# A change to a kernel

A Trainium2 kernel in raw Bass. Each change is traced through the code before it is run; then its result is given, and at the end why.

## The inputs

From the reference program:

~~~python
kernel_name = 'mk_xattn_ffn_d2_seqx_r8_5a8808'
~~~

The reference program's inputs, by name, type and shape:

~~~text
x: float32 [32, 128, 128]
ctx_1024: float32 [32, 128, 128]
L0_xattn_W_q: float32 [128, 128]
L0_xattn_W_k: float32 [128, 128]
L0_xattn_W_v: float32 [128, 128]
L0_xattn_W_o: float32 [128, 128]
L0_ffn_norm_w: float32 [128]
L0_ffn_wq: float32 [128, 2048]
L0_ffn_keys: float32 [8, 32, 2, 128]
L0_ffn_expert_down: float32 [1024, 128]
L0_ffn_expert_up: float32 [1024, 128]
L1_xattn_Wq: float32 [128, 128]
L1_xattn_bq: float32 [128]
L1_xattn_Wk: float32 [128, 128]
L1_xattn_bk: float32 [128]
L1_xattn_Wv: float32 [128, 128]
L1_xattn_bv: float32 [128]
L1_xattn_Wo: float32 [128, 128]
L1_xattn_bo: float32 [128]
L1_ffn_rhs: float32 [128, 128]
~~~

## The kernel

This version passes the check below. Parts that the changes do not touch are left out, as marked.

~~~python
from contextlib import ExitStack
import concourse.bass as bass
from concourse import mybir
F32 = mybir.dt.float32
BF16 = mybir.dt.bfloat16
ALU = mybir.AluOpType
ACT = mybir.ActivationFunctionType
AX_X = mybir.AxisListType.X
P = 128
HEADS = 16
DK = P // HEADS
VW = DK + 1
GROUP = 4
GROUPS = HEADS // GROUP
STRIDES = (1, 2, 4, 8)
NK1 = [P // s for s in STRIDES]
OFF1 = [sum(NK1[:c]) for c in range(GROUP)]
W1 = sum(NK1)
EH = 8
NKEY = 32
TOP = 16
EXPERTS = NKEY * NKEY
EC = EXPERTS // P
PAIRS = [(0, 1, 16), (1, 1, 8), (2, 1, 5), (3, 1, 4), (4, 1, 3), (5, 3, 2), (8, 8, 1)]
NCAND = sum(a * b for _, a, b in PAIRS)
EPS = 1e-5
QMAX = 127.0
ROUND = 12582912.0
LOW = -3.0e38
SCALE = 1.0 / float(DK) ** 0.5
WQ0, WK0, WV0, WO0, WQ1, WK1, WV1, WO1 = range(8)
KEYS, SUBQ, DOWN, RHS = 8, 12, 28, 36
SLOTS = 37
C_ID, C_COS, C_SIN, C_MASK = 0, P, 3 * P, 5 * P
C_ALL = 5 * P + GROUP
def wait(eng, sem, value):
    if isinstance(value, int) and value <= 0:
        return
    eng.wait_ge(sem, value)
def hold(eng, sem, value, held):
    wait(eng, sem, value)
    eng.sem_inc(held, 1)
def build(nc, x, ctxt, wq0, wk0, wv0, wo0, norm_w, subq, keys, down, up,
          wq1, bq1, wk1, bk1, wv1, bv1, wo1, bo1, rhs, table, out):
    TILES = x.shape[0]
    with ExitStack() as stack:
        def sb(name, shape, dt=F32):
            return stack.enter_context(nc.sbuf_tensor(name, shape, dt))
        def bank(name, cols=512):
            return stack.enter_context(nc.psum_tensor(name, [P, cols], F32))
        def sem(name):
            return stack.enter_context(nc.semaphore(name))
        const = sb("const", [P, C_ALL])
        ident = const[:, C_ID:C_ID + P]
# ... lines 55 to 57 left out
        wt = sb("wt", [P, SLOTS, P])
# ... lines 59 to 109 left out
        NS = 4
        NW = 4
# ... lines 112 to 129 left out
        c_rec = sb("c_rec", [P, HEADS])
        c_o = sb("c_o", [P, P])
        c_ot = sb("c_ot", [P, P])
        c_x3 = sb("c_x3", [P, P])
        d_st = sb("d_st", [P, 6])
        d_mv = sb("d_mv", [P, 2])
        d_r = sb("d_r", [P, 3])
        d_y = sb("d_y", [P, P])
# ... lines 138 to 144 left out
        M0 = bank("M0")
        M1 = bank("M1")
        SC = bank("SC", 1024)
        PT = bank("PT")
        H = bank("H", 1024)
# ... lines 150 to 161 left out
        S = {n: sem(n) for n in names}
        block = stack.enter_context(nc.Block())
        def steps(eng, step):
            for s in range(5):
                step(s, True, s >= 1, s >= 2, s >= 3, s >= 4)
            with eng.Fori(5, TILES) as s:
                step(s, True, True, True, True, True)
            for s in range(TILES, TILES + 4):
                step(s, False, s < TILES + 1, s < TILES + 2, s < TILES + 3, True)
        @block.sync
        def _(sp):
            weights = [(raw[:, WQ0 + i, :], w) for i, w in enumerate((wq0, wk0, wv0, wo0, wq1, wk1, wv1, wo1))]
            weights += [
                (const[:, :], table),
                (raw[:, KEYS:KEYS + 4, :], keys.rearrange("h k p d -> (h k p) d").rearrange("(c r) d -> r c d", r=P)),
                (raw[:, SUBQ:SUBQ + 16, :], subq.rearrange("i (c d) -> i c d", d=P)),
                (raw[:, DOWN:DOWN + EC, :], down.rearrange("(c r) d -> r c d", r=P)),
                (up_sb[:, :, :], up.rearrange("(c r) d -> r c d", r=P)),
                (raw[:, RHS, :], rhs),
                (cols[:, 0:1], norm_w.rearrange("(p a) -> p a", a=1)),
                (cols[:, 1:2], bq1.rearrange("(p a) -> p a", a=1)),
                (cols[:, 2:3], bk1.rearrange("(p a) -> p a", a=1)),
                (cols[:, 3:4], bv1.rearrange("(p a) -> p a", a=1)),
                (bo_rep[:, :], bo1.rearrange("(a n) -> a n", a=1).to_broadcast([P, P])),
            ]
            for to, of in weights:
                sp.dma_start(to, of).then_inc(S["w_loaded"], 16)
            assert len(weights) * 16 == LOADED
            def load_ctx(to, t, arrived):
                for at, first, stride in ((0, 0, 8), (16, 4, 8), (32, 2, 4), (64, 1, 2)):
                    n = P // stride
                    sp.dma_start(to[at:at + n, :],
                                 ctxt[t, :, :].rearrange("(n s) d -> s n d", s=stride)[first]).then_inc(arrived, 16)
            def step(s, A, F, G, C, D):
                ta, tc, td = s, s - 3, s - 4
                if A:
                    wait(sp, S["a_xn_ready"], ta)
                    sp.dma_start(a_x[:, :], x[ta, :, :]).then_inc(S["a_xin"], 16)
                    wait(sp, S["t_tr"], s)
                    load_ctx(a_ctx, ta, S["a_ctxin"])
                if C:
                    wait(sp, S["t_tr"], s)
                    load_ctx(c_ctx, tc, S["c_ctxin"])
                if A:
                    wait(sp, S["x1_ready"], ta)
                    sp.dma_start(a_xres[:, :], x[ta, :, :]).then_inc(S["a_xresin"], 16)
                if D:
                    sp.wait_ge(S["d_out_ready"], td + 1)
                    sp.dma_start(out[td, :, :], d_out[:, :]).then_inc(S["stored"], 16)
            steps(sp, step)
            sp.wait_ge(S["stored"], 16 * TILES)
        @block.tensor
        def _(pe):
            pe.wait_ge(S["w_loaded"], LOADED)
            banks = [M0[:, :], M1[:, :], PT[:, :], B0[:, :]]
            for r in range(ROUNDS):
                wait(pe, S["tr_copied"], r - 3)
                n = min(4, SLOTS - 4 * r)
                for j in range(n):
                    last = pe.transpose(banks[r % 4][:, j * P:(j + 1) * P], raw[:, 4 * r + j, :], ident)
                last.then_inc(S["tr_done"], 1)
            pe.wait_ge(S["tr_copied"], ROUNDS)
            for hp in range(2 * EH):
                h, half = hp // 2, hp % 2
                k0 = (h % 2) * 2 * NKEY + half
                last = pe.matmul(SC[:, hp * NKEY:(hp + 1) * NKEY], wt[:, SUBQ + hp, :],
                                 wt[:, KEYS + h // 2, k0:k0 + 2 * NKEY - 1:2], start=True, stop=True)
            last.then_inc(S["sim_done"], 1)
            pe.wait_ge(S["w_ready"], 1)
            pe.matmul(SC[:, 512:512 + P], bv_rep[:, :], wt[:, WO1, :], start=True, stop=True).then_inc(S["bo_done"], 1)
            pe.wait_ge(S["rq_ready"], 1)
            pe.transpose(H[:, 0:P], rhs_r[:, :], ident)
            pe.transpose(H[:, P:2 * P], rhs_srep[:, :], ident).then_inc(S["rq_done"], 1)
            pe.wait_ge(S["setup_dve"], 1)
            pe.wait_ge(S["setup_pool"], 4)
            def step(s, A, F, G, C, D):
                ta, tf, tg, tc, td = s, s - 1, s - 2, s - 3, s - 4
                def expert_head(h, half):
                    if h == 0:
                        pe.wait_ge(S["b_gelu"], 2 * tg + half + 1)
                    pe.wait_ge(S["b_w_ready"], EH * tg + h + 1)
                    for c in range(EC // 2 * half, EC // 2 * (half + 1)):
                        last = pe.matmul(H[:, c * P:(c + 1) * P], b_w[:, h % NW, c * P:(c + 1) * P], ident,
                                         start=(h == 0 and c % 4 == 0), stop=(h == EH - 1), is_transpose=True,
                                         skip_group_check=True)
                    last.then_inc(S["b_wtr"], 1)
                def hid(half):
                    wait(pe, S["b_cg_ready"], 2 * tg - 1 + half)
                    for c in range(EC // 2 * half, EC // 2 * (half + 1)):
                        last = pe.matmul(H[:, c * P:(c + 1) * P], down_t[:, c, :], b_xst[:, :], start=True, stop=True)
                    last.then_inc(S["b_hid"], 1)
                def score(g):
                    if g == 0:
                        pe.wait_ge(S["a_kbd_ready"], ta + 1)
                        wait(pe, S["c_exp"], 2 * tc)
                    if g >= 2:
                        pe.wait_ge(S["a_exp"], GROUPS * ta + g - 1)
                    pe.matmul(SC[:, (g % 2) * 512:(g % 2) * 512 + 512], a_qkt[32 * g:32 * g + 32, 0:P],
                              a_kbd[32 * g:32 * g + 32, :, :], start=True, stop=True).then_inc(S["a_score"], 1)
                def weights(g):
                    pe.wait_ge(S["a_exp"], GROUPS * ta + g + 1)
                    if g:
                        pe.wait_ge(S["a_ptcopy"], GROUPS * ta + g)
                    else:
                        wait(pe, S["c_ptcopy"], 2 * tc)
                    for j in range(GROUP):
                        last = pe.transpose(PT[:, j * P:(j + 1) * P], a_p[:, g % 2, j * P:(j + 1) * P], ident)
                    last.then_inc(S["a_ptr"], 1)
                def weigh(g):
                    pe.wait_ge(S["a_ptcopy"], GROUPS * ta + g + 1)
                    if g == 0:
                        pe.wait_ge(S["a_vready"], ta + 1)
                    for j in range(GROUP):
                        h = GROUP * g + j
                        last = pe.matmul(M1[:, h * VW:(h + 1) * VW], a_pt[:, g % 2, j * P:(j + 1) * P], a_v[:, h, :],
                                         start=True, stop=True)
                    last.then_inc(S["a_pv"], 1)
                def ffn(half):
                    pe.wait_ge(S["b_cg_ready"], 2 * tg + half + 1)
                    if half == 0:
                        if C:
                            pe.wait_ge(S["c_qt_ready"], tc + 1)
                            pe.wait_ge(S["c_kbd_ready"], tc + 1)
                        if F:
                            pe.wait_ge(S["b_sim_ready"], tf + 1)
                    for c in range(EC // 2 * half, EC // 2 * (half + 1)):
                        last = pe.matmul(B0[:, 0:P], b_cg[:, c * P:(c + 1) * P], up_sb[:, c, :],
                                         start=(c == 0), stop=(c == EC - 1))
                    last.then_inc(S["b_ffn"], 1)
                def score1(g):
                    if g == 0:
                        pe.wait_ge(S["c_kbd_ready"], tc + 1)
                        pe.wait_ge(S["c_qt_ready"], tc + 1)
                    if g >= 2:
                        pe.wait_ge(S["c_score"], GROUPS * tc + g - 1)
                    elif A:
                        pe.wait_ge(S["a_exp"], GROUPS * ta + 3 + g)
                    sc = 512 * (g % 2) + W1 * (g // 2)
                    pe.matmul(SC[:, sc:sc + W1], c_qt[32 * g:32 * g + 32, :], c_kbd[32 * g:32 * g + 32, :],
                              start=True, stop=True).then_inc(S["c_score"], 1)
                def weights1(j):
                    pe.wait_ge(S["c_exp"], 2 * tc + j + 1)
                    if j:
                        pe.wait_ge(S["c_ptcopy"], 2 * tc + j)
                    elif A:
                        pe.wait_ge(S["a_ptcopy"], GROUPS * ta + GROUPS)
                    for i in range(4):
                        last = pe.transpose(PT[:, i * P:(i + 1) * P],
                                            c_p[:, 2 * j + i // 2, (i % 2) * P:(i % 2 + 1) * P], ident)
                    last.then_inc(S["c_ptr"], 1)
                def weigh1(j):
                    pe.wait_ge(S["c_ptcopy"], 2 * tc + j + 1)
                    if j == 0:
                        pe.wait_ge(S["c_v_ready"], tc + 1)
                        if A:
                            pe.wait_ge(S["x1_ready"], ta + 1)
                    for i in range(2):
                        g = 2 * j + i
                        o = g * GROUP * VW
                        pe.matmul(M1[:, o:o + VW], c_pt[:, j, 2 * i * P:(2 * i + 1) * P], c_va[:, g, :],
                                  start=True, stop=True)
                        last = pe.matmul(M1[:, o + VW:o + GROUP * VW], c_pt[:, j, (2 * i + 1) * P:(2 * i + 2) * P],
                                         c_vb[:, g, :, :], start=True, stop=True)
                    last.then_inc(S["c_pv"], 1)
                if G:
                    hid(0)
                    hid(1)
                    expert_head(0, 0)
                    expert_head(0, 1)
                if A or C:
                    wait(pe, S["d_d_ready"], td)
                    if A:
                        pe.wait_ge(S["a_xn_ready"], ta + 1)
                        pe.wait_ge(S["a_ctxin"], 64 * ta + 64)
                        pe.transpose(M0[:, 0:P], a_xn[:, :], ident)
                        last = pe.transpose(M0[:, P:2 * P], a_ctx[:, :], ident)
                    if C:
                        pe.wait_ge(S["c_xn_ready"], tc + 1)
                        pe.wait_ge(S["c_ctxin"], 64 * tc + 64)
                        pe.transpose(M0[:, 2 * P:3 * P], c_xn[:, :], ident)
                        last = pe.transpose(M0[:, 3 * P:4 * P], c_ctx[:, :], ident)
                    last.then_inc(S["t_tr"], 1)
                if F:
                    pe.wait_ge(S["b_xs_ready"], tf + 1)
                    wait(pe, S["x2_ready"], tg)
                    pe.transpose(B0[:, 0:P], b_xs[:, :], ident).then_inc(S["b_tr"], 1)
                if G:
                    expert_head(1, 0)
                    expert_head(1, 1)
                if A:
                    pe.wait_ge(S["xct_ready"], s + 1)
                    wait(pe, S["x3_ready"], tc)
                    for i, w in enumerate((wt[:, WQ0, :], wt[:, WK0, :], swapped[:, 0, :], swapped[:, 1, :])):
                        last = pe.matmul(M1[:, i * P:(i + 1) * P], w, xct[:, (i % 2) * P:(i % 2 + 1) * P],
                                         start=True, stop=True)
                    last.then_inc(S["a_proj"], 1)
                    if C:
                        pe.wait_ge(S["c_ctxc_ready"], tc + 1)
                    pe.matmul(M0[:, 0:P], xct[:, P:2 * P], wt[:, WV0, :], start=True, stop=True)\
                        .then_inc(S["a_vproj"], 1)
                if C:
                    pe.wait_ge(S["xct_ready"], s + 1)
                    pe.wait_ge(S["c_ctxc_ready"], tc + 1)
                    pe.matmul(M0[:, P:2 * P], xct[:, 3 * P:4 * P], wt[:, WV1, :], start=True, stop=True)
                    pe.matmul(M0[:, 2 * P:3 * P], c_ctxc[:, :], wt[:, WV1, :], start=True, stop=True)\
                        .then_inc(S["c_vproj"], 1)
                if F:
                    pe.wait_ge(S["b_xst_ready"], tf + 1)
                    pe.matmul(B0[:, :], b_xst[:, :], w_sim[:, :], start=True, stop=True).then_inc(S["b_simmm"], 1)
                if G:
                    expert_head(2, 0)
                    expert_head(2, 1)
                if A:
                    score(0)
                    score(1)
                if C:
                    if F:
                        pe.wait_ge(S["b_sim_ready"], tf + 1)
                    elif G:
                        pe.wait_ge(S["x2_ready"], tg)
                    pe.matmul(B0[:, 0:P], wt[:, WQ1, :], xct[:, 2 * P:3 * P], start=True, stop=True)
                    pe.matmul(B0[:, P:2 * P], wt[:, WK1, :], xct[:, 3 * P:4 * P], start=True, stop=True)\
                        .then_inc(S["c_qkproj"], 1)
                if G:
                    expert_head(3, 0)
                    expert_head(3, 1)
                if D:
# ... lines 389 to 391 left out
                    if C:
                        pe.wait_ge(S["c_v_ready"], tc + 1)
                    pe.transpose(M0[:, 0:P], d_yq[:, :], ident).then_inc(S["d_ytr"], 1)
                if A:
                    score(2)
                    weights(0)
                if D:
                    pe.wait_ge(S["d_yqt_ready"], td + 1)
                    pe.matmul(M0[:, P:2 * P], d_yqt[:, :], rhs_q[:, :], start=True, stop=True).then_inc(S["d_int"], 1)
                if A:
                    score(3)
# ... lines 403 to 427 left out
                if A:
                    pe.wait_ge(S["a_o_ready"], ta + 1)
                    if D:
                        pe.wait_ge(S["d_d_ready"], td + 1)
                    pe.transpose(M0[:, 0:P], a_o[:, :], ident).then_inc(S["a_otr"], 1)
                if G:
                    expert_head(7, 0)
                    expert_head(7, 1)
                if A:
                    pe.wait_ge(S["a_ot_ready"], ta + 1)
                    pe.matmul(M1[:, 2 * P:3 * P], a_ot[:, :], wt[:, WO0, :], start=True, stop=True)\
                        .then_inc(S["a_wo"], 1)
                if C:
                    weights1(0)
                if G:
                    ffn(0)
                    ffn(1)
                if C:
                    weigh1(0)
                    weights1(1)
                    weigh1(1)
                    pe.wait_ge(S["c_o_ready"], tc + 1)
                    if D:
                        pe.wait_ge(S["d_d_ready"], td + 1)
                    pe.transpose(M0[:, 0:P], c_o[:, :], ident).then_inc(S["c_otr"], 1)
                    pe.wait_ge(S["c_ot_ready"], tc + 1)
                    pe.matmul(M1[:, 2 * P:3 * P], c_ot[:, :], wt[:, WO1, :], start=True, stop=True)\
                        .then_inc(S["c_wo"], 1)
            steps(pe, step)
        @block.scalar
        def _(act):
            act.wait_ge(S["setup_pool"], 4)
            act.wait_ge(S["setup_dve"], 1)
            def copy(to, of):
                return act.activation(to, of, ACT.Copy)
            def normalise(to, src, factor, shift, ready, done, t):
                act.wait_ge(ready, t + 1)
                act.activation(to, src, ACT.Identity, bias=shift, scale=factor).then_inc(done, 1)
            def step(s, A, F, G, C, D):
                ta, tf, tg, tc, td = s, s - 1, s - 2, s - 3, s - 4
                def exps(g):
                    act.wait_ge(S["a_max"], GROUPS * ta + g + 1)
                    if g >= 2:
                        act.wait_ge(S["a_ptr"], GROUPS * ta + g - 1)
                    for j in range(GROUP):
                        h = GROUP * g + j
                        sc = (g % 2) * 512 + j * P
                        last = act.activation(a_p[:, g % 2, j * P:(j + 1) * P], SC[:, sc:sc + P], ACT.Exp,
                                              bias=a_nmax[:, h:h + 1])
                    last.then_inc(S["a_exp"], 1)
                def take(g):
                    act.wait_ge(S["a_ptr"], GROUPS * ta + g + 1)
                    copy(a_pt[:, g % 2, :], PT[:, :]).then_inc(S["a_ptcopy"], 1)
                def exps1(j):
                    if j == 0:
                        act.wait_ge(S["c_max"], tc + 1)
                    for i in range(2):
                        g = 2 * j + i
                        for c in range(GROUP):
                            sc = 512 * i + j * W1 + OFF1[c]
                            last = act.activation(c_p[:, g, OFF1[c]:OFF1[c] + NK1[c]], SC[:, sc:sc + NK1[c]],
                                                  ACT.Exp, bias=c_nmax[:, c, g:g + 1])
                    last.then_inc(S["c_exp"], 1)
                def take1(j):
                    act.wait_ge(S["c_ptr"], 2 * tc + j + 1)
                    copy(c_pt[:, j, :], PT[:, :]).then_inc(S["c_ptcopy"], 1)
                if A:
                    wait(act, S["t_tr"], s)
                    normalise(a_xn[:, :], a_x[:, :], a_r[:, 0:1], a_r[:, 2:3], S["a_shift"], S["a_xn_ready"], ta)
                if C:
                    wait(act, S["t_tr"], s)
                    normalise(c_xn[:, :], x2[:, :], c_r[:, 0:1], c_r[:, 2:3], S["c_shift"], S["c_xn_ready"], tc)
                if G:
                    wait(act, S["x2_ready"], tg)
                    copy(g_x1[:, :], f_x1[:, :]).then_inc(S["g_kept"], 1)
                if F:
                    act.wait_ge(S["x1_ready"], tf + 1)
                    if G:
                        act.wait_ge(S["g_kept"], tg + 1)
                    copy(f_x1[:, :], x1[:, :]).then_inc(S["f_kept"], 1)
                if G:
                    for half in range(2):
# ... lines 510 to 512 left out
                    act.activation(unused[:, :], neghalf[:, :], ACT.Exp)
                if A or C:
                    act.wait_ge(S["t_tr"], s + 1)
                    if A:
                        wait(act, S["a_vproj"], ta)
                    if C:
                        wait(act, S["c_qkproj"], tc)
                    lo, hi = (0 if A else 2 * P), (4 * P if C else 2 * P)
                    copy(xct[:, lo:hi], M0[:, lo:hi]).then_inc(S["xct_ready"], 1)
                if F:
                    wait(act, S["b_tr"], tf)
                    normalise(b_xs[:, :], x1[:, :], b_r[:, 5:6], b_r[:, 6:7], S["b_shift"], S["b_xs_ready"], tf)
                if D:
                    wait(act, S["d_yr_ready"], td)
                    normalise(d_y[:, :], c_x3[:, :], d_r[:, 0:1], d_r[:, 2:3], S["d_shift"], S["d_y_ready"], td)
                if C:
                    for at, n in ((0, 64), (64, 32), (96, 32)):
                        last = copy(c_ctxc[:, at:at + n], M0[:, 3 * P:3 * P + n])
                    last.then_inc(S["c_ctxc_ready"], 1)
                if F:
                    act.wait_ge(S["b_tr"], tf + 1)
                    copy(b_xst[:, :], B0[:, 0:P]).then_inc(S["b_xst_ready"], 1)
                if A:
                    act.wait_ge(S["a_vproj"], ta + 1)
                    if C:
                        act.wait_ge(S["c_vproj"], tc + 1)
                    copy(a_v[:, :, 0:DK], M0[:, 0:P].rearrange("p (h d) -> p h d", d=DK)).then_inc(S["a_vready"], 1)
                if C:
                    act.wait_ge(S["c_vproj"], tc + 1)
                    if A:
                        act.wait_ge(S["a_vproj"], ta + 1)
                    va = M0[:, P:2 * P].rearrange("p (g c d) -> p g c d", c=GROUP, d=DK)
                    vb = M0[:, 2 * P:3 * P].rearrange("p (g c d) -> p g c d", c=GROUP, d=DK)
                    copy(c_va[:, :, 0:DK], va[:, :, 0, :])
                    for i, (p0, p1) in enumerate(((0, 64), (64, 96), (96, 128))):
                        last = copy(c_vb[p0:p1, :, i, 0:DK], vb[p0:p1, :, i + 1, :])
                    last.then_inc(S["c_v_ready"], 1)
                if F:
                    act.wait_ge(S["b_simmm"], tf + 1)
                    wait(act, S["b_t2"], tf)
                    copy(b_sim[:, :, :], B0[:, :].rearrange("p (h k) -> p h k", k=NKEY)).then_inc(S["b_sim_ready"], 1)
                if C:
                    act.wait_ge(S["c_qkproj"], tc + 1)
                    wait(act, S["c_score"], GROUPS * tc)
                    for c in range(GROUP):
                        last = act.activation(c_kbd[:, OFF1[c]:OFF1[c] + NK1[c]], B0[:, P:P + NK1[c]], ACT.Identity,
                                              bias=bk_mask[:, c:c + 1], scale=hmask[:, c:c + 1])
                    last.then_inc(S["c_kbd_ready"], 1)
                    act.wait_ge(S["c_qkproj"], tc + 1)
                    wait(act, S["c_score"], GROUPS * tc)
                    act.activation(c_qt[:, :], B0[:, 0:P], ACT.Identity, bias=cols[:, 4:5], scale=SCALE)\
                        .then_inc(S["c_qt_ready"], 1)
                if A:
                    exps(0)
                    exps(1)
                if D:
                    act.wait_ge(S["d_ytr"], td + 1)
                    copy(d_yqt[:, :], M0[:, 0:P]).then_inc(S["d_yqt_ready"], 1)
                if A:
                    take(0)
                    exps(2)
                    take(1)
# ... lines 575 to 577 left out
                if F:
                    act.wait_ge(S["b_sim_ready"], tf + 1)
                    wait(act, S["b_sum_ready"], EH * tf)
                    copy(b_simg[:, :, :], b_sim[:, :, :]).then_inc(S["b_simg_ready"], 1)
                if A:
                    act.wait_ge(S["a_otr"], ta + 1)
                    copy(a_ot[:, :], M0[:, 0:P]).then_inc(S["a_ot_ready"], 1)
                if C:
                    exps1(0)
                    exps1(1)
                    take1(0)
                    take1(1)
                    act.wait_ge(S["c_otr"], tc + 1)
                    copy(c_ot[:, :], M0[:, 0:P]).then_inc(S["c_ot_ready"], 1)
            steps(act, step)
        @block.gpsimd
        def _(pool):
            pool.memset(neghalf[:, :], -0.5)
            pool.memset(a_v[:, :, DK:VW], 1.0)
            pool.memset(c_va[:, :, DK:VW], 1.0)
            pool.memset(c_vb[:, :, :, :], 0.0)
            pool.memset(c_p[:, :, W1:2 * P], 0.0).then_inc(S["setup_pool"], 1)
            pool.wait_ge(S["setup_pool"], 1)
            for i, (p0, p1) in enumerate(((0, 64), (64, 96), (96, 128))):
                pool.memset(c_vb[p0:p1, :, i, DK:VW], 1.0).then_inc(S["setup_pool"], 1)
                pool.wait_ge(S["setup_pool"], i + 2)
            pool.wait_ge(S["setup_dve"], 1)
            def add_eps(mv, r, aggr, eps, t):
                hold(pool, aggr, t + 1, S["pool_held"])
                pool.tensor_scalar(r[:, 1:2], mv[:, 1:2], EPS, None, ALU.add).then_inc(eps, 1)
            def inverse_root(r, eps, rstd, t):
                pool.wait_ge(eps, t + 1)
                pool.tensor_tensor(r[:, 0:1], r[:, 1:2], neghalf[:, :], ALU.pow).then_inc(rstd, 1)
            def mean_shift(mv, factor, shift, ready, done, t):
                hold(pool, ready, t + 1, S["pool_held"])
                pool.tensor_scalar(shift, mv[:, 0:1], factor, -1.0, ALU.mult, ALU.mult).then_inc(done, 1)
            def pair_sums(t, h):
                if h == 0:
                    pool.wait_ge(S["b_simg_ready"], t + 1)
                wait(pool, S["b_w_ready"], EH * t + h + 1 - NS)
                pool.tensor_tensor(
                    b_sum[:, h % NS, :].rearrange("p (i j) -> p i j", j=NKEY),
                    b_simg[:, 2 * h, :].unsqueeze(2).to_broadcast([P, NKEY, NKEY]),
                    b_simg[:, 2 * h + 1, :].unsqueeze(1).to_broadcast([P, NKEY, NKEY]),
                    ALU.add).then_inc(S["b_sum_ready"], 1)
            def step(s, A, F, G, C, D):
# ... lines 624 to 632 left out
                if F:
# ... lines 634 to 644 left out
                    pool.wait_ge(S["b_p5"], tf + 1)
                    pool.tensor_tensor(b_r[:, 5:6], b_r[:, 1:2], b_r[:, 4:5], ALU.mult).then_inc(S["b_p6"], 1)
                    mean_shift(b_mv, b_r[:, 5:6], b_r[:, 6:7], S["b_p6"], S["b_shift"], tf)
                if D:
# ... lines 649 to 651 left out
                if C:
                    wait(pool, S["x3_ready"], tc)
                    pool.tensor_tensor(c_x2[:, :], x2[:, :], attn_bias[:, :], ALU.add).then_inc(S["c_kept"], 1)
                if A:
                    pool.wait_ge(S["a_rope_ready"], ta + 1)
                    wait(pool, S["a_score"], GROUPS * ta)
                    pool.tensor_tensor(a_qkt[:, :], a_rope[:, 0:2 * P], a_rope[:, 2 * P:4 * P], ALU.add)\
                        .then_inc(S["a_qk_ready"], 1)
# ... lines 660 to 692 left out
                if D:
                    pool.wait_ge(S["d_d_ready"], td + 1)
                    wait(pool, S["stored"], 16 * td)
                    pool.tensor_tensor(d_out[:, :], d_d[:, :], c_x3[:, :], ALU.add).then_inc(S["d_out_ready"], 1)
            steps(pool, step)
        @block.vector
        def _(dve):
            dve.wait_ge(S["w_loaded"], LOADED)
            dve.tensor_scalar(cols[:, 4:5], cols[:, 1:2], SCALE, None, ALU.mult)
            dve.tensor_scalar(bk_mask[:, :], hmask, cols[:, 2:3], None, ALU.mult)
            dve.tensor_copy(bv_rep[:, :], cols[:, 3:4].to_broadcast([P, P])).then_inc(S["w_ready"], 1)
            banks = [M0[:, :], M1[:, :], PT[:, :], B0[:, :]]
            for r in range(ROUNDS):
# ... lines 706 to 720 left out
            dve.wait_ge(S["w_ready"], 3)
            dve.reciprocal(rhs_amax[:, 2:3], rhs_amax[:, 1:2]).then_inc(S["w_ready"], 1)
            dve.tensor_copy(rhs_srep[:, :], rhs_amax[:, 1:2].to_broadcast([P, P]))
            dve.wait_ge(S["w_ready"], 4)
# ... lines 725 to 730 left out
            dve.wait_ge(S["sim_done"], 1)
            dve.tensor_scalar(w_sim[:, :], SC[:, 0:512], cols[:, 0:1], None, ALU.mult)
            dve.wait_ge(S["bo_done"], 1)
            dve.tensor_tensor(attn_bias[:, :], SC[:, 512:512 + P], bo_rep[:, :], ALU.add)
# ... lines 735 to 738 left out
            def row_stats(src, st, stat):
                dve.bn_stats(st[:, :], src).then_inc(stat, 1)
            def mean_var(st, mv, stat, aggr, t):
                hold(dve, stat, t + 1, S["dve_held"])
                dve.bn_aggr(mv[:, :], st[:, :]).then_inc(aggr, 1)
            def step(s, A, F, G, C, D):
                ta, tf, tg, tc, td = s, s - 1, s - 2, s - 3, s - 4
                def expert_weights(h):
                    dve.wait_ge(S["b_sum_ready"], EH * tg + h + 1)
                    wait(dve, S["b_wtr"], 2 * (EH * tg + h + 1 - NW))
                    dve.scalar_tensor_tensor(b_w[:, h % NW, :], b_sum[:, h % NS, :], b_thr[:, h:h + 1],
                                             b_sum[:, h % NS, :], ALU.is_ge, ALU.mult).then_inc(S["b_w_ready"], 1)
                def weighted(half):
                    dve.wait_ge(S["b_wtr"], 2 * (EH * tg + EH) - 1 + half)
                    wait(dve, S["b_ffn"], 2 * tg - 1 + half)
                    lo, hi = half * 512, half * 512 + 512
                    dve.tensor_tensor(b_cg[:, lo:hi], H[:, lo:hi], b_g[:, lo:hi], ALU.mult).then_inc(S["b_cg_ready"], 1)
                def largest(g):
                    dve.wait_ge(S["a_score"], GROUPS * ta + g + 1)
                    dve.tensor_reduce(a_nmax[:, GROUP * g:GROUP * (g + 1)],
                                      SC[:, (g % 2) * 512:(g % 2) * 512 + 512].rearrange("p (h k) -> p h k", k=P),
                                      AX_X, ALU.max, negate=True).then_inc(S["a_max"], 1)
                if A:
                    dve.wait_ge(S["a_xin"], 16 * ta + 16)
# ... lines 763 to 766 left out
                    row_stats(x2[:, :], c_st, S["c_stat"])
                    mean_var(c_st, c_mv, S["c_stat"], S["c_aggr"], tc)
                if F:
                    dve.wait_ge(S["x1_ready"], tf + 1)
                    row_stats(x1[:, :], b_st, S["b_stat"])
                    mean_var(b_st, b_mv, S["b_stat"], S["b_aggr"], tf)
                if G:
                    expert_weights(0)
                if D:
                    dve.wait_ge(S["c_wo"], td + 1)
                    dve.wait_ge(S["c_kept"], td + 1)
                    wait(dve, S["d_out_ready"], td)
                    dve.tensor_tensor(c_x3[:, :], M1[:, 2 * P:3 * P], c_x2[:, :], ALU.add).then_inc(S["x3_ready"], 1)
                    dve.wait_ge(S["x3_ready"], td + 1)
                    row_stats(c_x3[:, :], d_st, S["d_stat"])
                    mean_var(d_st, d_mv, S["d_stat"], S["d_aggr"], td)
                if G:
                    expert_weights(1)
                    expert_weights(2)
                    expert_weights(3)
                if A:
                    dve.wait_ge(S["a_proj"], ta + 1)
                    wait(dve, S["a_qk_ready"], ta)
                    dve.tensor_tensor(a_rope[:, :], M1[:, :], rope_t, ALU.mult).then_inc(S["a_rope_ready"], 1)
                if D:
                    dve.wait_ge(S["d_y_ready"], td + 1)
                    dve.tensor_reduce(d_s[:, 0:1], d_y[:, :], AX_X, ALU.max, apply_absolute_value=True)\
                        .then_inc(S["d_s1"], 1)
                    dve.wait_ge(S["d_s1"], td + 1)
                    dve.tensor_scalar(d_s[:, 1:2], d_s[:, 0:1], 1e-12, 1.0 / QMAX, ALU.max, ALU.mult)\
                        .then_inc(S["d_s2"], 1)
                    dve.wait_ge(S["d_s2"], td + 1)
                    dve.reciprocal(d_s[:, 2:3], d_s[:, 1:2]).then_inc(S["d_s3"], 1)
                    dve.wait_ge(S["d_s3"], td + 1)
                    dve.tensor_scalar(d_yr[:, :], d_y[:, :], d_s[:, 2:3], ROUND, ALU.mult, ALU.add)\
                        .then_inc(S["d_yr_ready"], 1)
                    dve.wait_ge(S["d_yr_ready"], td + 1)
                    dve.tensor_scalar(d_yc[:, :], d_yr[:, :], ROUND, QMAX, ALU.subtract, ALU.min)\
                        .then_inc(S["d_yc_ready"], 1)
                    dve.wait_ge(S["d_yc_ready"], td + 1)
                    dve.tensor_scalar(d_yq[:, :], d_yc[:, :], -QMAX, None, ALU.max).then_inc(S["d_yq_ready"], 1)
                if G:
                    expert_weights(4)
                if A:
                    largest(0)
# ... lines 812 to 818 left out
                if G:
                    expert_weights(5)
                if A:
                    largest(2)
# ... lines 823 to 836 left out
                if D:
                    dve.wait_ge(S["d_int"], td + 1)
                    dve.scalar_tensor_tensor(d_d[:, :], M0[:, P:2 * P], d_s[:, 1:2], rhs_row[:, :], ALU.mult, ALU.mult)\
                        .then_inc(S["d_d_ready"], 1)
                if A:
                    dve.wait_ge(S["a_pv"], GROUPS * ta + GROUPS)
                    heads = M1[:, 0:HEADS * VW].rearrange("p (h d) -> p h d", d=VW)
                    dve.reciprocal(a_rec[:, :], heads[:, :, DK]).then_inc(S["a_rec_ready"], 1)
                    dve.wait_ge(S["a_rec_ready"], ta + 1)
                    dve.tensor_tensor(a_o[:, :].rearrange("p (h d) -> p h d", d=DK), heads[:, :, 0:DK],
                                      a_rec[:, :].unsqueeze(2).to_broadcast([P, HEADS, DK]), ALU.mult)\
                        .then_inc(S["a_o_ready"], 1)
                if G:
                    expert_weights(7)
                if C:
                    dve.wait_ge(S["c_score"], GROUPS * tc + GROUPS)
                    sc = SC[:, :].rearrange("p (i k) -> p i k", k=512)[:, :, 0:2 * W1]\
                        .rearrange("p i (j k) -> p i j k", k=W1)
                    for c in range(GROUP):
                        last = dve.tensor_reduce(c_nmax[:, c, :].rearrange("p (j i) -> p i j", i=2),
                                                 sc[:, :, :, OFF1[c]:OFF1[c] + NK1[c]], AX_X, ALU.max, negate=True)
                    last.then_inc(S["c_max"], 1)
                if A:
                    dve.wait_ge(S["a_wo"], ta + 1)
                    dve.wait_ge(S["a_xresin"], 16 * ta + 16)
                    if F:
                        dve.wait_ge(S["f_kept"], tf + 1)
                    dve.tensor_tensor(x1[:, :], M1[:, 2 * P:3 * P], a_xres[:, :], ALU.add).then_inc(S["x1_ready"], 1)
                if F:
                    hold(dve, S["b_cand_ready"], tf + 1, S["dve_held"])
# ... lines 867 to 881 left out
                    dve.wait_ge(S["b_c3"], tf + 1)
                    dve.tensor_scalar(b_thr[:, :], b_ctop[:, :, TOP - 1], 0.0, None, ALU.max)\
                        .then_inc(S["b_thr_ready"], 1)
                if G:
                    dve.wait_ge(S["b_ffn"], 2 * tg + 2)
                    dve.wait_ge(S["g_kept"], tg + 1)
                    if C:
                        dve.wait_ge(S["c_kept"], tc + 1)
                    dve.tensor_tensor(x2[:, :], B0[:, 0:P], g_x1[:, :], ALU.add).then_inc(S["x2_ready"], 1)
                if C:
                    dve.wait_ge(S["c_pv"], 2 * tc + 2)
                    heads = M1[:, 0:HEADS * VW].rearrange("p (h d) -> p h d", d=VW)
                    dve.reciprocal(c_rec[:, :], heads[:, :, DK]).then_inc(S["c_rec_ready"], 1)
                    dve.wait_ge(S["c_rec_ready"], tc + 1)
                    dve.tensor_tensor(c_o[:, :].rearrange("p (h d) -> p h d", d=DK), heads[:, :, 0:DK],
                                      c_rec[:, :].unsqueeze(2).to_broadcast([P, HEADS, DK]), ALU.mult)\
                        .then_inc(S["c_o_ready"], 1)
                if F:
                    dve.wait_ge(S["b_thr_ready"], tf + 1)
            steps(dve, step)
ROUNDS = -(-SLOTS // 4)
LOADED = 19 * 16
_INS = ['x', 'ctx_1024', 'L0_xattn_W_q', 'L0_xattn_W_k', 'L0_xattn_W_v', 'L0_xattn_W_o', 'L0_ffn_norm_w', 'L0_ffn_wq',
        'L0_ffn_keys', 'L0_ffn_expert_down', 'L0_ffn_expert_up', 'L1_xattn_Wq', 'L1_xattn_bq', 'L1_xattn_Wk',
        'L1_xattn_bk', 'L1_xattn_Wv', 'L1_xattn_bv', 'L1_xattn_Wo', 'L1_xattn_bo', 'L1_ffn_rhs']
def constants():
    import numpy as np
    f = np.float32
    order = np.concatenate([np.arange(a, P, s) for a, s in ((0, 8), (4, 8), (2, 4), (1, 2))])
    inv_freq = f(1.0) / np.power(f(10000.0), np.arange(0, DK, 2, dtype=f) / f(DK)).astype(f)
    angle = np.outer(np.arange(P, dtype=f), inv_freq).astype(f)
    pair = (np.arange(P) % DK) // 2
    cos, sin = np.cos(angle).astype(f)[:, pair].T, np.sin(angle).astype(f)[:, pair].T
    sin = sin * np.where(np.arange(P) % 2 == 0, f(-1), f(1))[:, None]
# ... lines 916 to 918 left out
    t[:, C_SIN:C_SIN + P], t[:, C_SIN + P:C_SIN + 2 * P] = sin * f(SCALE), sin[:, order]
    t[np.arange(P), C_MASK + np.arange(P) // DK % GROUP] = 1.0
    return t
def kernel(**inputs):
# ... lines 923 to 929 left out
    args = [nc.dram_tensor(n, a.shape, _mybir.dt.from_np(a.dtype), kind="ExternalInput").ap() for n, a in arrays.items()]
    shape = arrays["in_x_dram"].shape
    out = nc.dram_tensor("out_dram", shape, _mybir.dt.float32, kind="ExternalOutput").ap()
# ... lines 933 to 936 left out
~~~

## The check

Each version is built for the chip and then run in the instruction-level simulator with its race detector on. The run must end, and the outputs must be finite and agree with the reference within bounds. A version can fail by a data race, a semaphore race, a deadlock, NaN or inf, wrong values, a read of memory that it has not written, or a refusal by the build. The simulator fills memory that was never written with NaN and refuses most reads of bytes that still belong to an earlier tile. The race detector takes semaphore waits and drains, with what follows from them, as order. Queue order serves between TensorE's matmuls and transposes, except in the row-tile case below; on another engine it does not order a compute instruction's write after an earlier compute instruction's read, whatever the distance. It also counts as data races, when nothing orders them, two engines on one PSUM bank and 32-partition quadrant, reads included; two matmuls from different row tiles of one tiling mode into one bank and quadrant; and two Pool instructions in which different Q7 cores both read or both write the same 16 partitions, the cores being counted from each operand's start partition. A wait on an engine's compute instruction covers its earlier compute instructions. Most reads of SBUF or PSUM bytes last written under another tensor's name are refused, padding included.

## Change 1, to the kernel above

~~~diff
--- before.py
+++ after.py
@@ -262,8 +262,8 @@
                     pe.wait_ge(S["a_exp"], GROUPS * ta + g + 1)
                     if g:
                         pe.wait_ge(S["a_ptcopy"], GROUPS * ta + g)
-                    else:
-                        wait(pe, S["c_ptcopy"], 2 * tc)
+                    elif D:
+                        pe.wait_ge(S["c_ptcopy"], 2 * td + 2)
                     for j in range(GROUP):
                         last = pe.transpose(PT[:, j * P:(j + 1) * P], a_p[:, g % 2, j * P:(j + 1) * P], ident)
                     last.then_inc(S["a_ptr"], 1)
@@ -300,21 +300,19 @@
                     pe.matmul(SC[:, sc:sc + W1], c_qt[32 * g:32 * g + 32, :], c_kbd[32 * g:32 * g + 32, :],
                               start=True, stop=True).then_inc(S["c_score"], 1)
                 def weights1(j):
-                    pe.wait_ge(S["c_exp"], 2 * tc + j + 1)
+                    pe.wait_ge(S["c_exp"], 2 * td + j + 1)
                     if j:
-                        pe.wait_ge(S["c_ptcopy"], 2 * tc + j)
-                    elif A:
-                        pe.wait_ge(S["a_ptcopy"], GROUPS * ta + GROUPS)
+                        pe.wait_ge(S["c_ptcopy"], 2 * td + j)
+                    else:
+                        pe.wait_ge(S["a_ptcopy"], GROUPS * ta if A else GROUPS * TILES)
                     for i in range(4):
                         last = pe.transpose(PT[:, i * P:(i + 1) * P],
                                             c_p[:, 2 * j + i // 2, (i % 2) * P:(i % 2 + 1) * P], ident)
                     last.then_inc(S["c_ptr"], 1)
                 def weigh1(j):
-                    pe.wait_ge(S["c_ptcopy"], 2 * tc + j + 1)
+                    pe.wait_ge(S["c_ptcopy"], 2 * td + j + 1)
                     if j == 0:
-                        pe.wait_ge(S["c_v_ready"], tc + 1)
-                        if A:
-                            pe.wait_ge(S["x1_ready"], ta + 1)
+                        pe.wait_ge(S["x1_ready"], ta if A else TILES)
                     for i in range(2):
                         g = 2 * j + i
                         o = g * GROUP * VW
@@ -326,6 +324,12 @@
                 if G:
                     hid(0)
                     hid(1)
+                if D:
+                    weights1(0)
+                    weigh1(0)
+                    weights1(1)
+                    weigh1(1)
+                if G:
                     expert_head(0, 0)
                     expert_head(0, 1)
                 if A or C:
@@ -348,20 +352,35 @@
                 if G:
                     expert_head(1, 0)
                     expert_head(1, 1)
+                if D:
+                    pe.wait_ge(S["c_o_ready"], td + 1)
+                    if C:
+                        pe.wait_ge(S["c_ctxc_ready"], tc + 1)
+                    if A or C:
+                        pe.wait_ge(S["xct_ready"], s + 1)
+                    pe.transpose(M0[:, 0:P], c_o[:, :], ident).then_inc(S["c_otr"], 1)
+                    pe.wait_ge(S["c_ot_ready"], td + 1)
+                    pe.matmul(M1[:, 2 * P:3 * P], c_ot[:, :], wt[:, WO1, :], start=True, stop=True)\
+                        .then_inc(S["c_wo"], 1)
                 if A:
                     pe.wait_ge(S["xct_ready"], s + 1)
-                    wait(pe, S["x3_ready"], tc)
+                    if D:
+                        pe.wait_ge(S["x3_ready"], td + 1)
                     for i, w in enumerate((wt[:, WQ0, :], wt[:, WK0, :], swapped[:, 0, :], swapped[:, 1, :])):
                         last = pe.matmul(M1[:, i * P:(i + 1) * P], w, xct[:, (i % 2) * P:(i % 2 + 1) * P],
                                          start=True, stop=True)
                     last.then_inc(S["a_proj"], 1)
                     if C:
                         pe.wait_ge(S["c_ctxc_ready"], tc + 1)
+                    if D:
+                        pe.wait_ge(S["c_ot_ready"], td + 1)
                     pe.matmul(M0[:, 0:P], xct[:, P:2 * P], wt[:, WV0, :], start=True, stop=True)\
                         .then_inc(S["a_vproj"], 1)
                 if C:
                     pe.wait_ge(S["xct_ready"], s + 1)
                     pe.wait_ge(S["c_ctxc_ready"], tc + 1)
+                    if D:
+                        pe.wait_ge(S["c_ot_ready"], td + 1)
                     pe.matmul(M0[:, P:2 * P], xct[:, 3 * P:4 * P], wt[:, WV1, :], start=True, stop=True)
                     pe.matmul(M0[:, 2 * P:3 * P], c_ctxc[:, :], wt[:, WV1, :], start=True, stop=True)\
                         .then_inc(S["c_vproj"], 1)
@@ -437,22 +456,9 @@
                     pe.wait_ge(S["a_ot_ready"], ta + 1)
                     pe.matmul(M1[:, 2 * P:3 * P], a_ot[:, :], wt[:, WO0, :], start=True, stop=True)\
                         .then_inc(S["a_wo"], 1)
-                if C:
-                    weights1(0)
                 if G:
                     ffn(0)
                     ffn(1)
-                if C:
-                    weigh1(0)
-                    weights1(1)
-                    weigh1(1)
-                    pe.wait_ge(S["c_o_ready"], tc + 1)
-                    if D:
-                        pe.wait_ge(S["d_d_ready"], td + 1)
-                    pe.transpose(M0[:, 0:P], c_o[:, :], ident).then_inc(S["c_otr"], 1)
-                    pe.wait_ge(S["c_ot_ready"], tc + 1)
-                    pe.matmul(M1[:, 2 * P:3 * P], c_ot[:, :], wt[:, WO1, :], start=True, stop=True)\
-                        .then_inc(S["c_wo"], 1)
             steps(pe, step)
         @block.scalar
         def _(act):
@@ -489,7 +495,7 @@
                                                   ACT.Exp, bias=c_nmax[:, c, g:g + 1])
                     last.then_inc(S["c_exp"], 1)
                 def take1(j):
-                    act.wait_ge(S["c_ptr"], 2 * tc + j + 1)
+                    act.wait_ge(S["c_ptr"], 2 * td + j + 1)
                     copy(c_pt[:, j, :], PT[:, :]).then_inc(S["c_ptcopy"], 1)
                 if A:
                     wait(act, S["t_tr"], s)
@@ -497,6 +503,9 @@
                 if C:
                     wait(act, S["t_tr"], s)
                     normalise(c_xn[:, :], x2[:, :], c_r[:, 0:1], c_r[:, 2:3], S["c_shift"], S["c_xn_ready"], tc)
+                if D:
+                    take1(0)
+                    take1(1)
                 if G:
                     wait(act, S["x2_ready"], tg)
                     copy(g_x1[:, :], f_x1[:, :]).then_inc(S["g_kept"], 1)
@@ -522,9 +531,6 @@
                 if F:
                     wait(act, S["b_tr"], tf)
                     normalise(b_xs[:, :], x1[:, :], b_r[:, 5:6], b_r[:, 6:7], S["b_shift"], S["b_xs_ready"], tf)
-                if D:
-                    wait(act, S["d_yr_ready"], td)
-                    normalise(d_y[:, :], c_x3[:, :], d_r[:, 0:1], d_r[:, 2:3], S["d_shift"], S["d_y_ready"], td)
                 if C:
                     for at, n in ((0, 64), (64, 32), (96, 32)):
                         last = copy(c_ctxc[:, at:at + n], M0[:, 3 * P:3 * P + n])
@@ -532,6 +538,9 @@
                 if F:
                     act.wait_ge(S["b_tr"], tf + 1)
                     copy(b_xst[:, :], B0[:, 0:P]).then_inc(S["b_xst_ready"], 1)
+                if D:
+                    act.wait_ge(S["c_otr"], td + 1)
+                    copy(c_ot[:, :], M0[:, 0:P]).then_inc(S["c_ot_ready"], 1)
                 if A:
                     act.wait_ge(S["a_vproj"], ta + 1)
                     if C:
@@ -541,6 +550,7 @@
                     act.wait_ge(S["c_vproj"], tc + 1)
                     if A:
                         act.wait_ge(S["a_vproj"], ta + 1)
+                    wait(act, S["c_pv"], 2 * tc)
                     va = M0[:, P:2 * P].rearrange("p (g c d) -> p g c d", c=GROUP, d=DK)
                     vb = M0[:, 2 * P:3 * P].rearrange("p (g c d) -> p g c d", c=GROUP, d=DK)
                     copy(c_va[:, :, 0:DK], va[:, :, 0, :])
@@ -562,6 +572,9 @@
                     wait(act, S["c_score"], GROUPS * tc)
                     act.activation(c_qt[:, :], B0[:, 0:P], ACT.Identity, bias=cols[:, 4:5], scale=SCALE)\
                         .then_inc(S["c_qt_ready"], 1)
+                if D:
+                    wait(act, S["d_yr_ready"], td)
+                    normalise(d_y[:, :], c_x3[:, :], d_r[:, 0:1], d_r[:, 2:3], S["d_shift"], S["d_y_ready"], td)
                 if A:
                     exps(0)
                     exps(1)
@@ -585,10 +598,6 @@
                 if C:
                     exps1(0)
                     exps1(1)
-                    take1(0)
-                    take1(1)
-                    act.wait_ge(S["c_otr"], tc + 1)
-                    copy(c_ot[:, :], M0[:, 0:P]).then_inc(S["c_ot_ready"], 1)
             steps(act, step)
         @block.gpsimd
         def _(pool):
@@ -773,6 +782,18 @@
                 if G:
                     expert_weights(0)
                 if D:
+                    dve.wait_ge(S["c_pv"], 2 * td + 2)
+                    heads = M1[:, 0:HEADS * VW].rearrange("p (h d) -> p h d", d=VW)
+                    dve.reciprocal(c_rec[:, :], heads[:, :, DK]).then_inc(S["c_rec_ready"], 1)
+                    dve.wait_ge(S["c_rec_ready"], td + 1)
+                    dve.tensor_tensor(c_o[:, :].rearrange("p (h d) -> p h d", d=DK), heads[:, :, 0:DK],
+                                      c_rec[:, :].unsqueeze(2).to_broadcast([P, HEADS, DK]), ALU.mult)\
+                        .then_inc(S["c_o_ready"], 1)
+                if G:
+                    expert_weights(1)
+                    expert_weights(2)
+                    expert_weights(3)
+                if D:
                     dve.wait_ge(S["c_wo"], td + 1)
                     dve.wait_ge(S["c_kept"], td + 1)
                     wait(dve, S["d_out_ready"], td)
@@ -780,10 +801,6 @@
                     dve.wait_ge(S["x3_ready"], td + 1)
                     row_stats(c_x3[:, :], d_st, S["d_stat"])
                     mean_var(d_st, d_mv, S["d_stat"], S["d_aggr"], td)
-                if G:
-                    expert_weights(1)
-                    expert_weights(2)
-                    expert_weights(3)
                 if A:
                     dve.wait_ge(S["a_proj"], ta + 1)
                     wait(dve, S["a_qk_ready"], ta)
@@ -888,14 +905,6 @@
                     if C:
                         dve.wait_ge(S["c_kept"], tc + 1)
                     dve.tensor_tensor(x2[:, :], B0[:, 0:P], g_x1[:, :], ALU.add).then_inc(S["x2_ready"], 1)
-                if C:
-                    dve.wait_ge(S["c_pv"], 2 * tc + 2)
-                    heads = M1[:, 0:HEADS * VW].rearrange("p (h d) -> p h d", d=VW)
-                    dve.reciprocal(c_rec[:, :], heads[:, :, DK]).then_inc(S["c_rec_ready"], 1)
-                    dve.wait_ge(S["c_rec_ready"], tc + 1)
-                    dve.tensor_tensor(c_o[:, :].rearrange("p (h d) -> p h d", d=DK), heads[:, :, 0:DK],
-                                      c_rec[:, :].unsqueeze(2).to_broadcast([P, HEADS, DK]), ALU.mult)\
-                        .then_inc(S["c_o_ready"], 1)
                 if F:
                     dve.wait_ge(S["b_thr_ready"], tf + 1)
             steps(dve, step)
~~~

### Trace

1. The hunks, in order.
- PE `weights(g)`: at g=0 the wait on `c_ptcopy` becomes `2 * td + 2` under D (bank PT).
- PE `weights1`/`weigh1`: counts change from tc to td; the A branch becomes `a_ptcopy >= GROUPS * ta` or `GROUPS * TILES`; `c_v_ready` is dropped; `x1_ready` becomes ta or TILES (PT, M1, c_p, c_pt, c_va, c_vb).
- PE: the four calls move to after `hid`, under D.
- PE: the `c_otr` transpose (M0) and `c_wo` (M1) move to after `expert_head(1, 1)`, with waits on `c_ctxc_ready` and `xct_ready`; `c_ot_ready` guards the value projections.
- PE: the old tail block is removed, its `d_d_ready` wait with it.
- ACT: `take1` moves to after `c_xn`; the `d_y` normalise to before `exps(0)`; the `c_ot` copy to after `b_xst`; the c_va/c_vb copies gain `wait(act, S["c_pv"], 2 * tc)`.
- DVE: the c_rec/c_o block moves to after `expert_weights(0)`; `expert_weights(1..3)` go before x3.

2. Flags and tiles. D at step s has td = s-4, which was tc at step s-1. C first holds at s=3 (tc=0), and D at s=4 (td=0). In the tail C holds for T..T+2 and D for T..T+3. So the c_exp of tile T-1 comes at step T+2, and its remaining work runs at T+3. Every tile gets each half once, so counts match: at s=4 `c_exp >= 1`, then `>= 2`; at s=T+3 `2(T-1)+1` and `2(T-1)+2`.

3. Is PT free when `weights1(0)` writes it? At s=4 it waits `a_ptcopy >= 16`, which is take(3) of tile 3. In the tail, at T+1, PT was last read by the preceding take1(1). `c_exp >= 2*td+1` comes from `exps1(0)` at step T, later on ACT than that take1, and a wait on an engine's compute instruction covers its earlier compute instructions. `weights(0)` then waits `c_ptcopy >= 2*td+2`. For s=1..3 there is no D; `a_exp >= GROUPS*ta+1` follows the preceding take(3) on ACT. PT is ordered.

4. c_p and c_pt. `exps1` at step s rewrites c_p after ACT has waited `c_ptr >= 2*td+2`, so both transposes have read it. `take1(0)` rewrites c_pt after `c_ptr >= 2*td+1`; the matmuls of the earlier `weigh1` precede that transpose on PE, and the skill page on TensorE states that matmuls complete in program order. Closed.

5. c_va/c_vb without `c_v_ready`: does `weigh1(0)` read written data? It waits `c_ptcopy >= 2*td+1`, from an ACT copy in step s, and the values of td were copied on ACT in step s-1. Overwriting at step s waits `c_pv >= 2*tc = 2*td+2`, both weigh1 halves. At s=3 the count is 0 and the wait vanishes correctly, since the buffers have no reader yet.

6. M1. `weigh1(0)` with A waits `x1_ready >= ta`, the last DVE read of M1 in the preceding step. In the tail the x3 of td-1 was the last reader, and `x1_ready >= TILES` does not cover it at T+1. Does something else? `c_exp >= 2*td+1` needs `exps1(0)` of step s-1, which waits `c_max`, and that reduce stands after x3 on DVE in step s-1. It is covered at T+1, T+2 and T+3. Inside the step, `c_wo` waits `c_o_ready`, DVE's read of the heads; `a_proj` waits `x3_ready >= td+1`. `a_wo` follows `a_ot_ready`, which follows `a_o_ready`.

7. M0, with bank conflicts in mind. `c_otr` writes columns 0:P. ACT's reads of the bank, xct and c_ctxc, are waited for by name. Dropping `d_d_ready` raises the read of M0[:, P:2P] for td-1: with A or C the `t_tr` block waits `d_d_ready >= td`. At T+3 that block is skipped, but `c_o_ready >= td+1` is a later DVE instruction than the d_d of step T+2. Afterwards PE waits `c_ot_ready` before `c_wo` and so before every later M0 write. Before `d_ytr`, C waits `c_v_ready`. No two engines meet there.

8. c_rec, c_o, c_ot, c_x3. The DVE rewrite of c_rec after its read by the multiply of the step before: DVE waited that tile's `c_wo`, which PE issued after `c_o_ready`, so a semaphore chain orders it, not the queue. The same wait covers PE's read of c_o. c_ot is rewritten after a new `c_otr`, later on PE than the old `c_wo`. c_x3 waits `d_out_ready >= td`, and ACT's read was covered by `d_y_ready` earlier on DVE. c_x2 is rewritten only at `x3_ready >= tc`, that is td+1.

9. Deadlock, at a middle step s=10 (td=6, tc=7, tg=8, tf=9, ta=10). PE: hid, weights1(0) (c_exp from step 9), weigh1(0) waits ACT's take1(0). ACT before take1 needs a_shift and c_shift, from statistics that DVE issues before its new `c_pv` wait. take1(1) needs PE's weights1(1), which follows weigh1(0). DVE's expert_weights(0) precedes the `c_pv` wait, so expert_head(0) cannot be stuck on it; gelu follows take1 and needs only hid.

10. Next: `expert_head(1)` needs expert_weights(1), after c_o on DVE, which needs `c_pv` from earlier PE work. `c_otr` needs xct and c_ctxc; ACT reaches c_ctxc after b_xs, whose b_shift comes from Pool's F part, ahead of its D part. ACT's c_ot copy follows b_xst, whose `b_tr` PE issues before expert_head(1). Then c_wo, x3, Pool's c_kept, a_rope, a_qk follow in that order.

11. Does the late `d_y` close a cycle? ACT now needs `c_qkproj` before it, PE's order being score(0), score(1), c_qkproj; DVE blocks on `d_y_ready` after a_rope. score(0) needs `a_kbd_ready`. DVE prints nothing between a_rope and `largest(0)` that makes it, nor does ACT before `exps(0)`, so it must come from Pool's left-out lines after `a_qk`. Those need no d_y as far as printed lines show. expert_head(2) needs b_w 3, now earlier on DVE. No cycle.

12. expert_weights(1..3) ahead of x3 need `b_sum_ready` 8*tg+2..4. `pair_sums` allows four ahead (NS = 4), but where Pool calls it is left out (part of step); if the calls for sums 1 to 3 of tg stood behind the same step's `d_aggr` wait on Pool there would be a cycle, which no printed line shows. The b_w slots need b_wtr only up to 2*8*tg, the preceding tile.

13. The remaining waits come from a single incrementing engine each, and no new operand, tile shape or memory is introduced. `GROUPS * ta if A else GROUPS * TILES` is chosen on a Python flag, so it is valid inside `Fori`.

14. Weighing: no fault was followed to a failure. The riskiest new access is `weigh1(0)` writing M1 in the tail, closed by `c_exp` through `c_max`, and the riskiest ordering is the unseen place of `pair_sums`. The forecast is that the run ends with correct values.

Verdict before the run: it passes the check (chance of passing: 82 in 100).

### Result

The version passed the check.

## Why change 1 passed

A near version deadlocked:

~~~text
DeadlockException: Deadlock detected!
simulate(): machine quiescent with 22 timeline(s) still parked — deadlock:
  Core 0: DVE waits for PE, PE waits for DVE.
  The program has branches, so an instruction said to be still to come may never run.
  Core 0: DVE is stuck at I-3489 (EventSemaphore, just before kernel.py:795): c_wo (Sem196) is 0 and must be >= 1. PE I-854 (Matmult, kernel.py:363) would add 1, but comes 10 instructions after I-840,
~~~

From that version to this one:

~~~diff
--- before.py
+++ after.py
@@ -790,4 +790,9 @@
                                       c_rec[:, :].unsqueeze(2).to_broadcast([P, HEADS, DK]), ALU.mult)\
                         .then_inc(S["c_o_ready"], 1)
+                if G:
+                    expert_weights(1)
+                    expert_weights(2)
+                    expert_weights(3)
+                if D:
                     dve.wait_ge(S["c_wo"], td + 1)
                     dve.wait_ge(S["c_kept"], td + 1)
@@ -797,8 +802,4 @@
                     row_stats(c_x3[:, :], d_st, S["d_stat"])
                     mean_var(d_st, d_mv, S["d_stat"], S["d_aggr"], td)
-                if G:
-                    expert_weights(1)
-                    expert_weights(2)
-                    expert_weights(3)
                 if A:
                     dve.wait_ge(S["a_proj"], ta + 1)
~~~

The easiest place to break it is the order between DVE's `expert_weights(1)` and its `c_wo` wait. The change puts `c_otr` and `c_wo` on PE after `expert_head(1, 0)` and `expert_head(1, 1)`. That head waits `b_w_ready >= EH * tg + 2`, and DVE makes that count in `expert_weights(1)`. PE's queue is in order, so `c_wo` cannot issue before it.

In the near version DVE reached `dve.wait_ge(S["c_wo"], td + 1)` before `expert_weights(1)`. The message shows `c_wo` at 0 with 1 needed, which is td=0, s=4, tg=2. The head would then need `b_w_ready` 18 while DVE had made 17. PE is likely held there: I-840 comes 10 instructions before the `c_wo` matmul I-854, about where the transposes of `expert_head(1, 0)` begin. The message names the two engines but its PE half is cut off.

This version issues `expert_weights(1)` to `(3)` between the c_o block and the `c_wo` wait. Their slots ask at most `b_wtr >= 16 * tg`, the preceding tile, so they cannot wait on this step's heads. In the passing kernel before the change, `c_wo` stood at the tail of the preceding step, so the old order was harmless. The rule, that a wait must not precede its own producer's prerequisite on an in-order queue, comes from the code; the message shows DVE's half of it.

The trace in hindsight. The forecast was right. Step 10 decided it: `expert_head(1)` needs `expert_weights(1)`, which stands after c_o and before the `c_wo` wait on DVE. Step 12 adds the `b_wtr` bound, at most 16 * tg for slots 1 to 3. The weighing in step 14 names M1 and `pair_sums` as the riskiest places, while the near version's run broke at the order of step 10. Steps 9, 11 and 12 rested on left-out lines: the gelu, the maker of `a_kbd_ready`, and the place of `pair_sums`. The pass settles that none of these closes a cycle in the simulated run; a run on the chip is not run.

To carry over. When a producer moves behind other work on an in-order queue, list every semaphore that work waits for, and check that the engine consuming the moved result issues its own increments among them, and those on which the other engines' increments depend, before it waits for the result.
